# A change to a kernel

A Trainium2 kernel in Tile. Each change is traced through the code before it is run; then its result is given, and at the end why.

## The kernel

This version passes the check below.

~~~python
from collections import deque, namedtuple
from contextlib import ExitStack
import concourse.bass as bass
import concourse.tile as tile
from concourse import mybir
from concourse.bass import ts
from concourse.masks import make_identity
from concourse._compat import with_exitstack
FP = mybir.dt.float32
BF = mybir.dt.bfloat16
I32 = mybir.dt.int32
AF = mybir.ActivationFunctionType
ALU = mybir.AluOpType
AX = mybir.AxisListType
PSUM = bass.MemoryType.PSUM
P = 128
QB = 512
SUPPRESS = 20.0
EPS = 1e-5
Piece = namedtuple("Piece", "run cost shared", defaults=(True,))
def spans(total, step):
    return [(a, min(step, total - a)) for a in range(0, total, step)]
@with_exitstack
def tile_cross_attention_stack(ctx: ExitStack, tc: tile.TileContext, t: dict, out: bass.AP):
    nc = tc.nc
    x, cond = t["x"], t["ctx_2048"]
    _, S, C = x.shape
    _, T, CT = cond.shape
    NQ = S // P
    NC = C // P
    NCT = CT // P
    NB = S // QB
    QT = QB // P
    TCH = spans(T, P)
    NT = len(TCH)
    TBK = spans(T, 512)
    NK = len(TBK)
    TAIL, NTAIL = TBK[-1]
    masked_names = ["L0_xattn_", "L2_xattn_", "L3_xattn_"]
    NP = 22
    const = ctx.enter_context(tc.tile_pool(name="const", bufs=1))
    weights = ctx.enter_context(tc.tile_pool(name="weights", bufs=2))
    heads = ctx.enter_context(tc.tile_pool(name="heads", bufs=2))
    probs = ctx.enter_context(tc.tile_pool(name="probs", bufs=NP))
    work = ctx.enter_context(tc.tile_pool(name="work", bufs=2))
    small = ctx.enter_context(tc.tile_pool(name="small", bufs=2))
    dram = ctx.enter_context(tc.tile_pool(name="dram", bufs=1, space=bass.MemoryType.DRAM))
    ps_o = ctx.enter_context(tc.tile_pool(name="ps_o", bufs=1, space=PSUM))
    ps_m = ctx.enter_context(tc.tile_pool(name="ps_m", bufs=1, space=PSUM))
    scores_pools = ctx.enter_context(ExitStack())
    ident = const.tile([P, P], FP, name="ident")
    make_identity(nc, ident)
    ones = const.tile([P, P], FP, name="ones")
    nc.vector.memset(ones, 1.0)
    class Scores:
        turn = 0
        def by_pairs(self):
            scores_pools.close()
            self.pairs = scores_pools.enter_context(tc.tile_pool(name="ps_s", bufs=2, space=PSUM))
            self.third = scores_pools.enter_context(tc.tile_pool(name="ps_b", bufs=1, space=PSUM))
            self.banks = None
        def singly(self):
            scores_pools.close()
            self.pairs = self.third = None
            self.banks = scores_pools.enter_context(tc.tile_pool(name="ps_t", bufs=6, space=PSUM))
        def pair(self, shape=(2, QB)):
            return self.pairs.tile([P, *shape], FP, name="s")
        def b(self):
            return self.third.tile([P, 2, QB], FP, name="b")
        def heads(self, three):
            if self.banks:
                return [self.banks.tile([P, 1, QB], FP, name="t") for _ in range(2)]
            self.turn += 1
            return [self.b() if three and self.turn % 3 == 0 else self.pair()]
    psum = Scores()
    psum.by_pairs()
    xs = const.tile([P, NB, NC, QB], FP, name="xs")
    x_rows = [probs.tile([P, QT, C], FP, name="p") for _ in range(NB)]
    for b in range(NB):
        nc.scalar.dma_start(
            out=x_rows[b], in_=x[0, ts(b, QB), :].rearrange("(n p) c -> p n c", p=P)
        )
    xT_dram = [dram.tile([NB, P, NC, QB], FP, name=f"xT{l}") for l in range(4)]
    ctxT_dram = dram.tile([P, NCT, T], FP, name="ctxT")
    NL = len(masked_names)
    NTOK = 4 * NL
    def token_numbers():
        idx = const.tile([P, NTOK], I32, name="tok_idx")
        for l, name in enumerate(masked_names):
            for s, which in ((0, "A"), (2, "B")):
                nc.sync.dma_start(
                    out=idx[:, 4 * l + s : 4 * l + s + 2],
                    in_=t[name + "token_indices_" + which]
                    .rearrange("(o s) -> o s", o=1).to_broadcast((P, 2)),
                )
        tok = const.tile([P, NTOK], FP, name="tok")
        nc.vector.tensor_copy(tok, idx)
        wrap = small.tile([P, NTOK], FP, name="wrap", bufs=1)
        nc.vector.tensor_scalar(wrap, tok, 0.0, float(T), ALU.is_lt, ALU.mult)
        nc.vector.tensor_tensor(tok, tok, wrap, ALU.add)
        return tok
    def key_order(tok):
        N = NT + NTAIL
        pos = probs.tile([P, N], FP, name="p")
        nc.gpsimd.iota(
            pos[:, :NT], pattern=[[P, NT]], base=0, channel_multiplier=1,
            allow_small_or_imprecise_dtypes=True,
        )
        nc.gpsimd.iota(
            pos[:, NT:], pattern=[[1, NTAIL]], base=TAIL, channel_multiplier=0,
            allow_small_or_imprecise_dtypes=True,
        )
        square = [P, NTOK, NTOK]
        def across(v):
            return v.rearrange("p (j o) -> p j o", o=1).to_broadcast(square)
        def along(v):
            return v.rearrange("p (o i) -> p o i", o=1).to_broadcast(square)
        before = probs.tile(square, FP, name="p")
        nc.gpsimd.memset(before, 1.0)
        nc.gpsimd.affine_select(
            before, before, pattern=[[1, NTOK], [-1, NTOK]], compare_op=ALU.is_gt, fill=0.0,
            base=0, channel_multiplier=0,
        )
        pair = probs.tile(square, FP, name="p")
        first = const.tile([P, NTOK], FP, name="first")
        keep = small.tile([P, NTOK], FP, name="keep", bufs=1)
        nc.vector.tensor_tensor(pair, across(tok), along(tok), ALU.is_equal)
        nc.vector.tensor_tensor(pair, pair, before, ALU.mult)
        nc.vector.tensor_reduce(first, pair, AX.X, ALU.max)
        nc.vector.tensor_scalar(first, first, 0.0, None, ALU.is_equal)
        nc.vector.scalar_tensor_tensor(first, tok, 0.0, first, ALU.is_ge, ALU.mult)
        nc.vector.scalar_tensor_tensor(first, tok, float(T), first, ALU.is_lt, ALU.mult)
        rank = const.tile([P, NTOK], FP, name="rank")
        nc.vector.tensor_tensor(pair, along(tok), across(tok), ALU.is_lt)
        nc.vector.tensor_tensor(pair, pair, along(first), ALU.mult)
        nc.vector.tensor_reduce(rank, pair, AX.X, ALU.add)
        count = small.tile([P, 1], FP, name="count", bufs=1)
        nc.vector.tensor_reduce(count, first, AX.X, ALU.add)
        where = small.tile([P, NTOK], FP, name="where", bufs=1)
        nc.vector.tensor_tensor(where, tok, rank, ALU.subtract)
        nc.vector.tensor_tensor(where, where, first, ALU.mult)
        nc.vector.tensor_scalar(keep, first, -4.0 * T, 4.0 * T, ALU.mult, ALU.add)
        nc.vector.tensor_tensor(where, where, keep, ALU.add)
        mine = small.tile([P, NTOK], FP, name="mine", bufs=1)
        nc.vector.tensor_tensor(mine, tok, first, ALU.mult)
        wide = [P, N, NTOK]
        def tokens_of(v):
            return v.rearrange("p (o j) -> p o j", o=1).to_broadcast(wide)
        def at_positions(v):
            return v.rearrange("p (n o) -> p n o", o=1).to_broadcast(wide)
        test = probs.tile(wide, FP, name="p")
        src = const.tile([P, N], FP, name="src")
        spec = probs.tile([P, N], FP, name="p")
        place = probs.tile([P, N], FP, name="p")
        nc.vector.tensor_tensor(test, at_positions(pos), tokens_of(where), ALU.is_ge)
        nc.vector.tensor_reduce(src, test, AX.X, ALU.add)
        nc.vector.tensor_tensor(src, src, pos, ALU.add)
        nc.vector.tensor_scalar(place, pos, count, float(T), ALU.add, ALU.subtract)
        nc.vector.scalar_tensor_tensor(src, place, 0.0, src, ALU.is_lt, ALU.mult)
        nc.vector.tensor_tensor(test, at_positions(place), tokens_of(rank), ALU.is_equal)
        nc.vector.tensor_tensor(test, test, tokens_of(mine), ALU.mult)
        nc.vector.tensor_reduce(spec, test, AX.X, ALU.add)
        nc.vector.tensor_tensor(src, src, spec, ALU.add)
        rows = const.tile([P, NT], I32, name="src_rows")
        nc.vector.tensor_copy(rows, src[:, :NT])
        return rows, src[:, NT:]
    def width(c):
        return sum(m for _, m in TCH[c : c + 2])
    def context_slice(c, held):
        a = TCH[c][0]
        n = width(c)
        ct = work.tile([P, NCT, 2 * P], FP, name="ct", bufs=3)
        nc.sync.dma_start(out=ct[:, :, :n], in_=ctxT_dram[:, :, a : a + n])
        held[c] = lambda k: ct[:, k, :n]
    def first_context_slice(i):
        tiles = [probs.tile([P, 2, 512], FP, name="p") for _ in range(NCT // 2)]
        a0, n0 = TBK[i]
        for c in range(4 * i, min(4 * i + 4, NT)):
            a, n = TCH[c]
            rows = probs.tile([P, CT], FP, name="p")
            nc.gpsimd.indirect_dma_start(
                out=rows[:n, :], out_offset=None, in_=cond[0],
                in_offset=bass.IndirectOffsetOnAxis(ap=src_rows[:n, c : c + 1], axis=0),
            )
            pt = psum.pair((NCT, P))
            for k in range(NCT):
                nc.tensor.transpose(pt[:, k, :n], rows[:n, ts(k, P)], ident[:n, :n])
            for k, ct in zip(range(0, NCT, 2), tiles):
                to = ct[:, :, a - a0 : a - a0 + n]
                if k:
                    nc.vector.tensor_copy(to, pt[:, k : k + 2, :n])
                else:
                    nc.scalar.copy(to, pt[:, k : k + 2, :n])
        for k, ct in zip(range(0, NCT, 2), tiles):
            nc.sync.dma_start(out=ctxT_dram[:, k : k + 2, a0 : a0 + n0], in_=ct[:, :, :n0])
        return lambda c, k: tiles[k // 2][
            :, k % 2, TCH[c][0] - a0 : TCH[c][0] - a0 + width(c)
        ]
    RA, RB, RE = 0, 3, 6
    HALVES = (0, 64)
    tail_keys = [const.tile([P, NTAIL], BF, name=f"tail_keys{l}") for l in range(NL)]
    bias_rows = const.tile([P, S], BF, name="bias_rows")
    def three_parts(src, shape, put):
        rest = src
        for i in range(2):
            part = small.tile([P, *shape], BF, name=f"part{i}")
            nc.vector.tensor_copy(part, rest)
            nc.vector.tensor_copy(put(i), part)
            less = small.tile([P, *shape], FP, name=f"less{i}")
            nc.vector.tensor_tensor(less, rest, part, ALU.subtract)
            rest = less
        nc.vector.tensor_copy(put(2), rest)
    def token_rows():
        masks = probs.tile([P, 2, NQ], FP, name="p")
        with nc.allow_non_contiguous_dma(reason="2048 values of a mask, once"):
            nc.sync.dma_start(out=masks[:, 0, :], in_=t["mask_S_fk1"].rearrange("(n p) -> p n", p=P))
            nc.sync.dma_start(out=masks[:, 1, :], in_=t["mask_S_fk0"].rearrange("(n p) -> p n", p=P))
        nc.vector.tensor_scalar(masks, masks, -1.0, 1.0, ALU.mult, ALU.add)
        nc.vector.tensor_scalar(masks, masks, -SUPPRESS, None, ALU.mult)
        bias_cols = probs.tile([P, QT, P], FP, name="p")
        nc.gpsimd.memset(bias_cols, 0.0)
        parts = probs.tile([P, 6, NQ], FP, name="p")
        for m in range(2):
            three_parts(masks[:, m, :], [NQ], lambda i: parts[:, 3 * m + i, :])
        row_of = small.tile([P, 2], FP, name="row_of", bufs=1)
        for j, (r0, r1) in enumerate(((RA, RB), (RB, RE))):
            for h in HALVES:
                nc.vector.tensor_reduce(
                    row_of[h : h + 64, j : j + 1], ident[h : h + 64, h + r0 : h + r1], AX.X, ALU.add
                )
        for b in range(NB):
            for h in HALVES:
                nc.vector.tensor_copy(
                    bias_cols[:, :, h + RA : h + RE],
                    parts[:, :, b * QT : (b + 1) * QT].rearrange("p r q -> p q r"),
                )
            pt = ps_m.tile([P, QT, P], FP, name="pm")
            for q in range(QT):
                nc.tensor.transpose(pt[:, q, :], bias_cols[:, q, :], ident)
            nc.vector.tensor_copy(bias_rows[:, ts(b, QB)], pt.rearrange("p a b -> p (a b)"))
        for l in range(NL):
            marks = probs.tile([P, 2, NTAIL], FP, name="p")
            for to, j in ((0, 0), (1, 2)):
                nc.vector.tensor_scalar(
                    marks[:, to, :], src_tail, tok[:, 4 * l + j : 4 * l + j + 1], None,
                    ALU.is_equal,
                )
                nc.vector.scalar_tensor_tensor(
                    marks[:, to, :], src_tail, tok[:, 4 * l + j + 1 : 4 * l + j + 2],
                    marks[:, to, :], ALU.is_equal, ALU.max,
                )
            only = probs.tile([P, NTAIL], FP, name="p")
            nc.vector.tensor_tensor(only, marks[:, 0, :], marks[:, 1, :], ALU.is_gt)
            nc.vector.tensor_scalar(tail_keys[l], only, row_of[:, 0:1], None, ALU.mult)
            nc.vector.scalar_tensor_tensor(
                tail_keys[l], marks[:, 1, :], row_of[:, 1:2], tail_keys[l], ALU.mult, ALU.add
            )
    bo_of = []
    with nc.allow_non_contiguous_dma(reason="columns of 256 values"):
        for name in masked_names:
            bo_of.append(const.tile([P, NC], FP, name="bo_" + name))
            nc.gpsimd.dma_start(out=bo_of[-1], in_=t[name + "bo"].rearrange("(k p) -> p k", p=P))
    normw = const.tile([P, NC], FP, name="normw")
    with nc.allow_non_contiguous_dma(reason="one column of 256 values"):
        nc.gpsimd.dma_start(out=normw, in_=t["L1_xattn_norm_w"].rearrange("(k p) -> p k", p=P))
    QUARTERS = (0, 32, 64, 96)
    den_rows = const.tile([P, 4], FP, name="den_rows")
    one_row = const.tile([P, 1], FP, name="one_row")
    sel = const.tile([64, 4, 4, 32], FP, name="sel")
    nc.gpsimd.memset(sel, 0.0)
    for h, r in enumerate(QUARTERS):
        nc.gpsimd.tensor_copy(den_rows[:, h : h + 1], ident[:, r + 16 : r + 17])
        nc.gpsimd.tensor_copy(
            sel[:, :, h, :16], ident[:64, :64].rearrange("p (g d) -> p g d", d=16)
        )
    nc.vector.tensor_reduce(one_row, den_rows, AX.X, ALU.add)
    factors = dram.tile([NB, P, QT], FP, name="factors")
    def two_values(v, wv, c, ct):
        f = wv.shape[2]
        chunks = TCH[c : c + 2]
        m = chunks[0][1]
        pv = ps_m.tile([P, QB // P, P], FP, name="pm")
        for d, (_, md) in enumerate(chunks):
            for k in range(NCT):
                nc.tensor.matmul(
                    pv[:md, d, :f], ct(k)[:, d * P : d * P + md], wv[:, k, :],
                    start=(k == 0), stop=(k == NCT - 1),
                )
        nc.scalar.copy(v[:m, c : c + len(chunks), :], pv[:m, : len(chunks), :f])
    class Block:
        pass
    class Masked:
        BLOCKS, HEADS = 8, 2
        SUBS = [(0, 1)]
        def __init__(self, l):
            self.l, self.name = l, masked_names[l]
        def load(self, n):
            u = Block()
            u.layer, u.n = self, n
            u.kT = u.v = None
            u.wq = weights.tile([P, NC, P], FP, name="wq")
            u.wk = weights.tile([P, NCT, P], FP, name="wk", bufs=1)
            u.wv = weights.tile([P, NCT, P], FP, name="wv", bufs=1)
            for to, w in ((u.wq, "Wq"), (u.wk, "Wk"), (u.wv, "Wv")):
                nc.sync.dma_start(
                    out=to,
                    in_=t[self.name + w][:, ts(n, P)].rearrange("(k p) f -> p k f", p=P),
                )
            return u
        def load_wo(self, u):
            u.wo = weights.tile([P, C], FP, name="wo")
            nc.sync.dma_start(out=u.wo, in_=t[self.name + "Wo"][ts(u.n, P), :])
        def projections(self, u):
            def keys(c, ct):
                if u.kT is None:
                    u.kT = heads.tile([P, T], FP, name="kT")
                a, n = TCH[c][0], width(c)
                pk = ps_m.tile([P, QB], FP, name="pm")[:, :n]
                for k in range(NCT):
                    nc.tensor.matmul(pk, u.wk[:, k, :], ct(k), start=(k == 0), stop=(k == NCT - 1))
                nc.scalar.copy(u.kT[:, a : a + n], pk)
            def values(c, ct):
                if u.v is None:
                    u.v = heads.tile([P, NT, P], FP, name="v")
                two_values(u.v, u.wv, c, ct)
            return keys, values
        def own_keys(self, u):
            return []
        def own_values(self, u):
            return []
        def query_pieces(self, unit):
            xt = unit.transposed_x()
            def queries():
                unit.q = heads.tile([P, QB], FP, name="q", bufs=3)
                pq = ps_m.tile([P, QB], FP, name="pm")
                for k in range(NC):
                    nc.tensor.matmul(
                        pq, unit.u.wq[:, k, :], xt[:, k, :], start=(k == 0), stop=(k == NC - 1)
                    )
                nc.scalar.mul(unit.q, pq, 64 ** -0.5)
            return [(7, Piece(queries, 2.0))]
    class Grouped:
        BLOCKS = 4
        SUBS = [(0, 1, 2, 3)]
        name = "L1_xattn_"
        ks = vs = None
        def load(self, n):
            u = Block()
            u.layer, u.n = self, n
            u.kT = u.v = None
            if n == 0:
                self.wk = weights.tile([P, NCT, 64], FP, name="wk", bufs=1)
                self.wv = weights.tile([P, NCT, 64], FP, name="wv", bufs=1)
                for to, w in ((self.wk, "wk"), (self.wv, "wv")):
                    nc.sync.dma_start(
                        out=to, in_=t[self.name + w].rearrange("(k p) f -> p k f", p=P)
                    )
            u.wq = weights.tile([P, NC, 4, 32], FP, name="wq")
            nc.gpsimd.memset(u.wq, 0.0)
            with nc.allow_non_contiguous_dma(reason="16 columns of a head at a time"):
                for k in range(NC):
                    nc.sync.dma_start(
                        out=u.wq[:, k, :, :16],
                        in_=t[self.name + "wq"][ts(k, P), ts(n, 64)].rearrange(
                            "p (h d) -> p h d", d=16
                        ),
                    )
            for k in range(NC):
                nc.gpsimd.tensor_scalar(
                    u.wq[:, k], u.wq[:, k], normw[:, k : k + 1], None, ALU.mult
                )
            return u
        def load_wo(self, u):
            u.wo = weights.tile([P, C], FP, name="wo")
            nc.gpsimd.memset(u.wo, 0.0)
            for h, r in enumerate(QUARTERS):
                nc.sync.dma_start(
                    out=u.wo[r : r + 16, :],
                    in_=t[self.name + "wo"][64 * u.n + 16 * h : 64 * u.n + 16 * h + 16, :],
                )
        def projections(self, u):
            if u.n:
                return None
            def keys(c, ct):
                if self.ks is None:
                    self.ks = heads.tile([64, T], FP, name="ks", bufs=1)
                a, n = TCH[c][0], width(c)
                pk = ps_m.tile([P, QB], FP, name="pm")[:64, :n]
                for k in range(NCT):
                    nc.tensor.matmul(
                        pk, self.wk[:, k, :], ct(k), start=(k == 0), stop=(k == NCT - 1)
                    )
                nc.scalar.copy(self.ks[:, a : a + n], pk)
            def values(c, ct):
                if self.vs is None:
                    self.vs = heads.tile([P, NT, 64], FP, name="vs", bufs=1)
                two_values(self.vs, self.wv, c, ct)
            return keys, values
        def own_keys(self, u):
            def spread(a, n):
                if u.kT is None:
                    u.kT = heads.tile([P, T], FP, name="kT")
                pk = ps_m.tile([P, QB], FP, name="pm")[:, :n]
                nc.tensor.matmul(
                    pk, sel[:, u.n].rearrange("p h d -> p (h d)"), self.ks[:, a : a + n],
                    start=True, stop=True,
                )
                nc.scalar.activation(u.kT[:, a : a + n], pk, AF.Identity, bias=one_row)
            return [Piece(lambda a=a, n=n: spread(a, n), n / 512) for a, n in TBK]
        def own_values(self, u):
            def spread():
                u.v = heads.tile([P, NT, 32], FP, name="v")
                nc.gpsimd.memset(u.v, 0.0)
                nc.gpsimd.memset(u.v[:, :, 16:17], 1.0)
                for c0, n, m in ((0, NT - 1, P), (NT - 1, 1, TCH[-1][1])):
                    nc.gpsimd.tensor_copy(
                        u.v[:m, c0 : c0 + n, :16], self.vs[:m, c0 : c0 + n, ts(u.n, 16)]
                    )
            return [Piece(spread, 0.0)]
        def query_pieces(self, unit):
            xt = unit.transposed_x()
            factor = work.tile([P, QB], FP, name="factor")
            src = factors[unit.b].rearrange("p q -> (p q)").rearrange("(o n) -> o n", o=1)
            nc.sync.dma_start(out=factor, in_=src.to_broadcast((P, QB)))
            def queries():
                unit.q = heads.tile([P, QB], FP, name="q", bufs=3)
                pq = ps_m.tile([P, QB], FP, name="pm")
                for k in range(NC):
                    nc.tensor.matmul(
                        pq, unit.u.wq[:, k].rearrange("p h d -> p (h d)"), xt[:, k, :],
                        start=(k == 0), stop=(k == NC - 1),
                    )
                nc.vector.tensor_tensor(unit.q, pq, factor, ALU.mult)
            return [(7, Piece(queries, 2.0))]
    layers = [Masked(0), Grouped(), Masked(1), Masked(2)]
    def first_x(b):
        pt = psum.pair()
        for k in range(NC):
            for q in range(QT):
                nc.tensor.transpose(pt[:, k, ts(q, P)], x_rows[b][:, q, ts(k, P)], ident)
        nc.scalar.copy(xs[:, b, 0, :], pt[:, 0, :])
        nc.vector.tensor_copy(xs[:, b, 1, :], pt[:, 1, :])
    def keep(l, b):
        nc.sync.dma_start(out=xT_dram[l][b], in_=xs[:, b])
    def norm_factors(l, b):
        held = {}
        def squares():
            held["x"] = work.tile([P, NC, QB], FP, name="xT")
            nc.scalar.activation(held["x"], xs[:, b], AF.Square)
        def rms():
            pt = ps_m.tile([P, QT], FP, name="pm")
            for q in range(QT):
                for k in range(NC):
                    nc.tensor.matmul(
                        pt[:, q : q + 1], held["x"][:, k, columns(q)], ones[:, :1],
                        start=(k == 0), stop=(k == NC - 1),
                    )
            by = small.tile([P, QT], FP, name="rms")
            nc.vector.tensor_scalar(by, pt, 16.0 / C, 16.0 * EPS, ALU.mult, ALU.add)
            nc.scalar.activation(by, by, AF.Sqrt)
            nc.vector.reciprocal(by, by)
            with nc.allow_non_contiguous_dma(reason="512 values, four at a time"):
                nc.sync.dma_start(out=factors[b], in_=by)
        return [
            (9, Piece(lambda: keep(l, b), 0.0)), (9, Piece(squares, 0.0)),
            (10, Piece(rms, 1.5)),
        ]
    def rows_out(b):
        pt = psum.pair((QT, C))
        for q in range(QT):
            for k in range(NC):
                nc.tensor.transpose(pt[:, q, ts(k, P)], xs[:, b, k, ts(q, P)], ident)
        rows = work.tile([P, QT, C], FP, name="ct", bufs=3)
        half = QT // 2
        nc.scalar.copy(rows[:, :half, :], pt[:, :half, :])
        nc.vector.tensor_copy(rows[:, half:, :], pt[:, half:, :])
        for q0 in (0, half):
            nc.sync.dma_start(
                out=out[0, b * QB + q0 * P : b * QB + (q0 + half) * P, :].rearrange(
                    "(n p) c -> p n c", p=P
                ),
                in_=rows[:, q0 : q0 + half, :],
            )
    def columns(q):
        return slice(q, QB, QT)
    def on_all_partitions(cols, to):
        n = cols.shape[1]
        rows = dram.tile([4, P, QT], FP, name="cols", bufs=4)[:n]
        with nc.allow_non_contiguous_dma(reason="1024 values, four at a time"):
            nc.sync.dma_start(out=rows.rearrange("h p q -> p h q"), in_=cols)
        for tile_, heads_ in to:
            src = rows[heads_].rearrange("(o h) p q -> o (h p q)", o=1)
            nc.sync.dma_start(out=tile_, in_=src.to_broadcast(tile_.shape))
    class Unit:
        def __init__(self, l, u, b, sub):
            self.l, self.u, self.b, self.sub = l, u, b, sub
            self.layer = u.layer
            self.pair = self.layer.SUBS[sub]
            self.masked = isinstance(self.layer, Masked)
            self.p = [None] * NT
        def rows(self, h):
            size = P // len(self.pair)
            return slice(size * h, size * h + size)
        def transposed_x(self):
            if self.masked and self.u.n == 0:
                return xs[:, self.b]
            xt = work.tile([P, NC, QB], FP, name="xT")
            nc.sync.dma_start(out=xt, in_=xT_dram[self.l][self.b])
            return xt
        def masked_scores(self, c):
            a, m = TCH[c]
            s = psum.pair()
            for h in range(2):
                r = self.rows(h)
                nc.tensor.matmul(
                    s[:m, h, :], self.u.kT[r, a : a + m], self.q[r, :],
                    start=True, stop=(a != TAIL),
                )
            if a == TAIL:
                for h in range(2):
                    r = self.rows(h)
                    nc.tensor.matmul(
                        s[:m, h, :], tail_keys[self.layer.l][r, :], bias_rows[r, ts(self.b, QB)],
                        start=False, stop=True,
                    )
            p = self.p[c] = probs.tile([P, 2, QB], FP, name="p")
            nc.scalar.copy(p[:m], s[:m])
            if c == 1:
                self.top = work.tile([P, 2, QB], FP, name="top", bufs=1)
                nc.vector.tensor_tensor(self.top, s, self.p[0], ALU.max)
            elif c:
                nc.vector.tensor_tensor(self.top[:m], s[:m], self.top[:m], ALU.max)
        def row_maxima(self, i, h, s):
            full = QT * (NK - 1)
            r = self.rows(h)
            if i < full:
                q, k = divmod(i, NK - 1)
                todo = [(q, *TBK[k], 0)]
            else:
                todo = [(q, TAIL, NTAIL, q * NTAIL) for q in range(QT)]
            for q, a, n, at in todo:
                nc.tensor.matmul(
                    s[:, at : at + n], self.q[r, columns(q)], self.u.kT[r, a : a + n],
                    start=True, stop=True,
                )
                yield
        def row_maximum(self, i, h, s):
            if i == 0 and h == 2:
                self.top = small.tile([P, 4, QT, NK], FP, name="row_top")
            of = slice(h, h + s.shape[1])
            q, k = divmod(i, NK - 1)
            if q < QT:
                nc.vector.tensor_reduce(self.top[:, of, q, k : k + 1], s, AX.X, ALU.max)
            else:
                nc.vector.tensor_reduce(
                    self.top[:, of, :, NK - 1],
                    s[:, :, : QT * NTAIL].rearrange("p h (q k) -> p h q k", k=NTAIL),
                    AX.X, ALU.max,
                )
        def maxima(self):
            ntop = small.tile([P, len(self.pair), QT], FP, name="ntop")
            if self.masked:
                pt = psum.pair((2, QT, P))
                for h in range(2):
                    for q in range(QT):
                        nc.tensor.transpose(pt[:, h, q, :], self.top[:, h, columns(q)], ident)
                nc.vector.tensor_reduce(ntop, pt, AX.X, ALU.max, negate=True)
                self.spread = work.tile([P, 2, QB], FP, name="spread", bufs=1)
                on_all_partitions(
                    ntop, [(self.spread.rearrange("n h q -> n (h q)"), slice(0, 2))]
                )
            else:
                nc.vector.tensor_reduce(ntop, self.top, AX.X, ALU.max, negate=True)
                on_all_partitions(
                    ntop,
                    [(self.q[r + 16 : r + 17, :], slice(h, h + 1)) for h, r in enumerate(QUARTERS)],
                )
        def maxima_spread(self):
            self.less = psum.b()
            nc.scalar.copy(self.less, self.spread)
        def subtract(self, c):
            m = TCH[c][1]
            nc.vector.tensor_tensor(self.p[c][:m], self.p[c][:m], self.less[:m], ALU.add)
        def masked_exp(self, c):
            m = TCH[c][1]
            p = self.p[c]
            nc.scalar.activation(p[:m], p[:m], AF.Exp)
            if c == 0:
                self.sums = work.tile([P, 2, QB], FP, name="sums")
                nc.gpsimd.tensor_copy(self.sums, p)
            else:
                nc.gpsimd.tensor_tensor(self.sums[:m], self.sums[:m], p[:m], ALU.add)
        def scores_again(self, c, h, s):
            a, m = TCH[c]
            r = self.rows(h)
            nc.tensor.matmul(
                s[:m], self.u.kT[r, a : a + m], self.q[r, :], start=True, stop=True
            )
            yield
        def grouped_exp(self, c, h, s):
            m = TCH[c][1]
            if h % 2 == 0:
                p = probs.tile([P, 2, QB], FP, name="p")
                self.p[c] = (self.p[c] or ()) + (p,)
            of = slice(h % 2, h % 2 + s.shape[1])
            nc.scalar.activation(self.p[c][h // 2][:m, of, :], s[:m], AF.Exp)
        def values(self, c, part=None):
            u = self.u
            _, m = TCH[c]
            if c == 0 and not part:
                self.po = ps_o.tile([P, QB], FP, name="po")
            for h in range(len(self.pair)):
                r = self.rows(h)
                if self.masked:
                    to, v, p = self.po[r, :], u.v[:m, c, r], self.p[c][:m, h, :]
                else:
                    at = ts(part, QB // 2)
                    to, v = self.po[r, at], u.v[:m, c, :]
                    p = self.p[c][h // 2][:m, h % 2, at]
                nc.tensor.matmul(
                    to, v, p, start=(c == 0 and not part), stop=(c == NT - 1 and part != 0)
                )
            if c == NT - 1 and part != 0:
                self.oT = work.tile([P, QB], FP, name="oT", bufs=1)
                nc.scalar.copy(self.oT, self.po)
        @property
        def last(self):
            return self.sub == len(self.layer.SUBS) - 1
        def denominators(self):
            rden = small.tile([P, len(self.pair), QT], FP, name="rden")
            if self.masked:
                h = 0
                for pt in psum.heads(False):
                    of = range(h, h + pt.shape[1])
                    pt = pt.rearrange("p h (q k) -> p h q k", k=P)
                    for h in of:
                        for q in range(QT):
                            nc.tensor.transpose(
                                pt[:, h - of[0], q, :], self.sums[:, h, columns(q)], ident
                            )
                    h += 1
                    nc.vector.tensor_reduce(rden[:, of[0] : h, :], pt, AX.X, ALU.add)
                nc.vector.reciprocal(rden, rden)
            else:
                pd = ps_m.tile([P, QT, 4], FP, name="pm")
                for q in range(QT):
                    nc.tensor.matmul(
                        pd[:, q, :], self.oT[:, columns(q)], den_rows, start=True, stop=True
                    )
                nc.vector.reciprocal(rden, pd.rearrange("p q h -> p h q"))
            self.by = work.tile([P, QB], FP, name="by", bufs=1)
            on_all_partitions(
                rden,
                [(self.by[self.rows(h)], slice(h, h + 1)) for h in range(len(self.pair))],
            )
        def divide(self):
            nc.gpsimd.tensor_tensor(self.oT, self.oT, self.by, ALU.mult)
        def project(self):
            k = 0
            for py in psum.heads(False):
                of = range(k, k + py.shape[1])
                for k in of:
                    nc.tensor.matmul(
                        py[:, k - of[0], :], self.u.wo[:, ts(k, P)], self.oT, start=True, stop=True
                    )
                k += 1
                if self.masked and self.u.n == self.layer.BLOCKS - 1:
                    for j in of:
                        bo, to = bo_of[self.layer.l][:, j : j + 1], xs[:, self.b, j, :]
                        nc.vector.scalar_tensor_tensor(
                            to, py[:, j - of[0], :], bo, to, ALU.add, ALU.add
                        )
                else:
                    to = xs[:, self.b, of[0] : k, :]
                    nc.vector.tensor_tensor(to, py, to, ALU.add)
        def finish(self):
            return [
                (3, Piece(self.denominators, 1.0, not self.masked)),
                (5, Piece(self.divide, 0.0)), (8, Piece(self.project, 2.0, False)),
            ]
    blocks = [(l, n) for l, layer in enumerate(layers) for n in range(layer.BLOCKS)]
    tok = token_numbers()
    made = {(0, 0): layers[0].load(0)}
    src_rows, src_tail = key_order(tok)
    units = []
    for i, (l, n) in enumerate(blocks):
        for b in range(NB):
            for sub in range(len(layers[l].SUBS)):
                units.append((i, b, sub))
    of = {}
    def unit_of(k):
        if k not in of:
            i, b, sub = units[k]
            of[k] = Unit(blocks[i][0], made[blocks[i]], b, sub)
        return of[k]
    for b in range(NB):
        first_x(b)
        keep(0, b)
        if b == 0:
            for _, piece in layers[0].query_pieces(unit_of(0)):
                piece.run()
    keys, values = layers[0].projections(made[0, 0])
    for i in range(NK):
        ct = first_context_slice(i)
        for c in range(4 * i, min(4 * i + 4, NT), 2):
            keys(c, lambda k: ct(c, k))
            values(c, lambda k: ct(c, k))
    layers[0].load_wo(made[0, 0])
    class Pieces:
        def __init__(self):
            self.fill, self.later = deque(), deque()
            self.due = {}
            self.credit = 0.0
        def at(self, step, found):
            for steps, piece in found:
                self.due.setdefault(step + steps, []).append(piece)
        def steps(self, steps, share, cost):
            self.credit = max(min(self.credit + share - cost, 2.5), -2.5)
            taken = False
            for step in steps:
                for piece in self.due.pop(step, ()):
                    piece.run()
                    self.credit -= piece.cost
                    taken |= piece.shared
            while self.fill and not taken and self.credit + cost >= self.fill[0].cost / 2:
                piece = self.fill.popleft()
                piece.run()
                self.credit -= piece.cost
                taken = piece.shared
        def release(self):
            self.fill.extend(self.later)
            self.later.clear()
        def flush(self):
            self.release()
            while self.fill:
                self.fill.popleft().run()
        def left(self):
            return sum(piece.cost for queue in (self.fill, self.later) for piece in queue)
    pieces = Pieces()
    def start_block(i):
        if i + 1 == len(blocks):
            return
        l, n = blocks[i + 1]
        layer = layers[l]
        nxt = made[l, n] = layer.load(n)
        loads, held = deque(), {}
        def chunks(make, cost):
            def piece(c):
                make(c, held[c])
                if loads:
                    loads.popleft()()
            loads.extend(lambda c=c: context_slice(c, held) for c in range(0, NT, 2))
            return [Piece(lambda c=c: piece(c), cost(c)) for c in range(0, NT, 2)]
        makers = layer.projections(nxt)
        first, second = [], []
        if makers:
            first = chunks(makers[0], lambda c: width(c) / P)
            second = chunks(makers[1], lambda c: float(len(TCH[c : c + 2])))
            for _ in range(3):
                loads.popleft()()
        first += layer.own_keys(nxt)
        second += layer.own_values(nxt)
        grouped = i and not isinstance(layers[blocks[i - 1][0]], Masked)
        (pieces.later if grouped else pieces.fill).extend(first)
        pieces.later.extend(second)
    def after(k):
        i, b, _ = units[k]
        l, n = blocks[i]
        if n + 1 < layers[l].BLOCKS or not of[k].last:
            return []
        if l + 1 == len(layers):
            return [(9, Piece(lambda: rows_out(b), 1.0))]
        if isinstance(layers[l + 1], Masked):
            return [(9, Piece(lambda: keep(l + 1, b), 0.0))]
        return norm_factors(l + 1, b)
    DELAY, LAG = 5, 2
    N = len(units) * NT
    class Step:
        def __init__(self, step):
            self.step = step
            self.ka, self.ca = divmod(step, NT)
            kb, self.cb = divmod(step - NT - DELAY, NT)
            self.kv, self.cv = divmod(step - NT - DELAY - LAG, NT)
            self.scoring = unit_of(self.ka) if self.ka < len(units) else None
            self.exping = of[kb] if 0 <= kb < len(units) else None
            self.valuing = of[self.kv] if 0 <= self.kv < len(units) else None
        def begin(self):
            if not self.scoring or self.ca:
                return
            i, b, sub = units[self.ka]
            place = b * len(self.scoring.layer.SUBS) + sub
            if place == 0:
                pieces.flush()
                start_block(i)
            if place == 2 and i + 1 < len(blocks):
                layers[blocks[i + 1][0]].load_wo(made[blocks[i + 1]])
        def end(self):
            if self.scoring and self.ca == 5 and self.ka + 1 < len(units):
                ahead = unit_of(self.ka + 1)
                pieces.at(self.step - self.ca, ahead.layer.query_pieces(ahead))
            if self.valuing and self.cv == NT - 1:
                k = self.kv
                pieces.at(self.step, self.valuing.finish() + after(k))
                if units[k + 1 : k + 2] and units[k + 1][0] != units[k][0]:
                    pieces.release()
        def share(self):
            if self.scoring:
                per_block = NB * len(self.scoring.layer.SUBS)
                i, b, sub = units[self.ka]
                left = per_block - (b * len(self.scoring.layer.SUBS) + sub) - self.ca / NT
                own = 7.0 if self.scoring.masked else 5.0
                spent = 1.0 if self.scoring.masked and self.ca == NT - 1 else 0.0
                return (pieces.left() + own * left) / (NT * left), spent
            return 0.0, 0.0
        def grouped(self, three):
            def bank(tiles, j):
                return tiles[j][:, 0, :] if len(tiles) == 2 else tiles[0][:, j, :]
            scoring = self.scoring if self.scoring and not self.scoring.masked else None
            exping = self.exping if self.exping and not self.exping.masked else None
            valuing = self.valuing if self.valuing and not self.valuing.masked else None
            for part in range(2):
                tops = psum.heads(three) if scoring else []
                exps = psum.heads(three) if exping else []
                of_tops, of_exps = 2 * (1 - part), 2 * part
                going = []
                for j in range(2):
                    if tops:
                        going.append(scoring.row_maxima(self.ca, of_tops + j, bank(tops, j)))
                    if exps:
                        going.append(exping.scores_again(self.cb, of_exps + j, bank(exps, j)))
                while going:
                    going = [of_head for of_head in going if next(of_head, going) is None]
                for j, tile_ in enumerate(tops):
                    scoring.row_maximum(self.ca, of_tops + j, tile_)
                for j, tile_ in enumerate(exps):
                    exping.grouped_exp(self.cb, of_exps + j, tile_)
                if valuing:
                    valuing.values(self.cv, part)
    def masked(unit):
        return unit and unit.masked
    for first in range(0, N + NT + DELAY + LAG + 16, 2):
        pair = [Step(first), Step(first + 1)]
        if any(masked(x.scoring) for x in pair):
            if psum.banks:
                psum.by_pairs()
        elif pair[0].exping and not pair[0].exping.masked and not psum.banks:
            psum.singly()
        kn, cn = divmod(first + 2 - NT - DELAY, NT)
        ahead = of[kn] if cn == 0 and 0 <= kn < len(units) and of[kn].masked else None
        three = not ahead and not any(masked(x.exping) for x in pair)
        for x in pair:
            x.begin()
        if first == 4:
            token_rows()
        for x in pair:
            if masked(x.exping):
                if x.cb == 0 and x is pair[1]:
                    x.exping.maxima_spread()
                x.exping.subtract(x.cb)
        for x in pair:
            if masked(x.scoring):
                x.scoring.masked_scores(x.ca)
        ends = all(masked(x.valuing) for x in pair) and pair[0].cv == NT - 1
        if ends:
            pair[0].valuing.values(NT - 1)
        for x in pair:
            if masked(x.exping):
                x.exping.masked_exp(x.cb)
        if ahead:
            ahead.maxima_spread()
        if not ends:
            for x in pair:
                if masked(x.valuing):
                    x.valuing.values(x.cv)
        together = [pair] if masked(pair[0].scoring) and masked(pair[1].exping) else [pair[:1], pair[1:]]
        for some in together:
            for x in some:
                x.grouped(three)
                x.end()
            shares = [x.share() for x in some]
            pieces.steps([x.step for x in some], *map(sum, zip(*shares)))
        if ends:
            pair[1].valuing.values(0)
        for x in pair:
            if x.scoring and x.ca == NT - 1:
                x.scoring.maxima()
    last = {}
    order = mybir.DependencyInfo(mybir.DependencyClass.NoSync, mybir.DependencyReason.DATA)
    for ins in nc.cur_bb.bb.instructions:
        if ins.engine in (nc.tensor.engine, nc.scalar.engine, nc.vector.engine):
            if ins.engine in last:
                tc.add_manual_dep(ins, last[ins.engine].name, order, reason="written order")
            last[ins.engine] = ins
_PARTS = {
    "L0_xattn_": ["Wq", "Wk", "Wv", "Wo", "bo", "token_indices_A", "token_indices_B"],
    "L1_xattn_": ["wq", "wk", "wv", "wo", "norm_w"],
    "L2_xattn_": ["Wq", "Wk", "Wv", "Wo", "bo", "token_indices_A", "token_indices_B"],
    "L3_xattn_": ["Wq", "Wk", "Wv", "Wo", "bo", "token_indices_A", "token_indices_B"],
}
_INS = ["x", "ctx_2048", "mask_S_fk1", "mask_S_fk0"] + [p + n for p, ns in _PARTS.items() for n in ns]
def kernel(**inputs):
    import numpy as _np
    import concourse.bacc as _bacc
    import concourse.tile as _tile
    from concourse import mybir as _mybir
    from concourse.bass_utils import run_bass_kernel_spmd as _run
    nc = _bacc.Bacc("TRN2", target_bir_lowering=False, num_devices=1)
    arrays, aps = {}, {}
    for name in _INS:
        a = _np.ascontiguousarray(inputs[name])
        arrays[f"in_{name}_dram"] = a
        aps[name] = nc.dram_tensor(
            f"in_{name}_dram", a.shape, _mybir.dt.from_np(a.dtype), kind="ExternalInput"
        ).ap()
    shape = arrays["in_x_dram"].shape
    out = nc.dram_tensor("out_0_dram", shape, _mybir.dt.float32, kind="ExternalOutput").ap()
    with _tile.TileContext(nc) as tc:
        tile_cross_attention_stack(tc, aps, out)
    r = _run(nc, [arrays], core_ids=[0])
    return r.results[0]["out_0_dram"]
~~~

## The check

Each version is built for the chip and then run in the instruction-level simulator with its race detector on. The run must end, and the outputs must be finite and agree with the reference within bounds. A version can fail by a data race, a semaphore race, a deadlock, NaN or inf, wrong values, a read of memory that it has not written, or a refusal by the build. The simulator fills memory that was never written with NaN and refuses most reads of bytes that still belong to an earlier tile. Tile gives a tile its slot at its first write; tiles of one tag take their slots in the order in which the code first writes them, while other ready work may be reordered; a deadlock over slots is found when the kernel is built.

## Change 1, to the kernel above

~~~diff
--- before.py
+++ after.py
@@ -338,7 +338,7 @@
                         pq, unit.u.wq[:, k, :], xt[:, k, :], start=(k == 0), stop=(k == NC - 1)
                     )
                 nc.scalar.mul(unit.q, pq, 64 ** -0.5)
-            return [(7, Piece(queries, 2.0))]
+            return [(11, Piece(queries, 2.0))]
     class Grouped:
         BLOCKS = 4
         SUBS = [(0, 1, 2, 3)]
@@ -462,8 +462,8 @@
             with nc.allow_non_contiguous_dma(reason="512 values, four at a time"):
                 nc.sync.dma_start(out=factors[b], in_=by)
         return [
-            (9, Piece(lambda: keep(l, b), 0.0)), (9, Piece(squares, 0.0)),
-            (10, Piece(rms, 1.5)),
+            (11, Piece(lambda: keep(l, b), 0.0)), (11, Piece(squares, 0.0)),
+            (12, Piece(rms, 1.5)),
         ]
     def rows_out(b):
         pt = psum.pair((QT, C))
@@ -674,9 +674,10 @@
                     to = xs[:, self.b, of[0] : k, :]
                     nc.vector.tensor_tensor(to, py, to, ALU.add)
         def finish(self):
+            last = 10 if self.masked else 8
             return [
-                (3, Piece(self.denominators, 1.0, not self.masked)),
-                (5, Piece(self.divide, 0.0)), (8, Piece(self.project, 2.0, False)),
+                (2 if self.masked else 3, Piece(self.denominators, 1.0, not self.masked)),
+                (5, Piece(self.divide, 0.0)), (last, Piece(self.project, 2.0, False)),
             ]
     blocks = [(l, n) for l, layer in enumerate(layers) for n in range(layer.BLOCKS)]
     tok = token_numbers()
@@ -714,19 +715,31 @@
         def at(self, step, found):
             for steps, piece in found:
                 self.due.setdefault(step + steps, []).append(piece)
-        def steps(self, steps, share, cost):
-            self.credit = max(min(self.credit + share - cost, 2.5), -2.5)
-            taken = False
+        def own(self, steps):
+            cost, taken = 0.0, False
             for step in steps:
                 for piece in self.due.pop(step, ()):
                     piece.run()
-                    self.credit -= piece.cost
-                    taken |= piece.shared
-            while self.fill and not taken and self.credit + cost >= self.fill[0].cost / 2:
+                    cost += piece.cost
+                    taken |= piece.shared and piece.cost > 0
+            return cost, taken
+        def pair(self, steps, pairs):
+            cost, taken = self.own(steps)
+            many = len(self.fill) + len(self.later) > pairs
+            while self.fill and not taken and (many or not cost):
+                piece = self.fill.popleft()
+                piece.run()
+                cost += piece.cost
+                taken = piece.shared and piece.cost > 0
+        def steps(self, steps, share):
+            self.credit = max(min(self.credit + share, 2.5), -2.5)
+            cost, taken = self.own(steps)
+            self.credit -= cost
+            while self.fill and not taken and self.credit >= self.fill[0].cost / 2:
                 piece = self.fill.popleft()
                 piece.run()
                 self.credit -= piece.cost
-                taken = piece.shared
+                taken = piece.shared and piece.cost > 0
         def release(self):
             self.fill.extend(self.later)
             self.later.clear()
@@ -769,9 +782,9 @@
         if n + 1 < layers[l].BLOCKS or not of[k].last:
             return []
         if l + 1 == len(layers):
-            return [(9, Piece(lambda: rows_out(b), 1.0))]
+            return [(11, Piece(lambda: rows_out(b), 1.0))]
         if isinstance(layers[l + 1], Masked):
-            return [(9, Piece(lambda: keep(l + 1, b), 0.0))]
+            return [(11, Piece(lambda: keep(l + 1, b), 0.0))]
         return norm_factors(l + 1, b)
     DELAY, LAG = 5, 2
     N = len(units) * NT
@@ -795,7 +808,7 @@
             if place == 2 and i + 1 < len(blocks):
                 layers[blocks[i + 1][0]].load_wo(made[blocks[i + 1]])
         def end(self):
-            if self.scoring and self.ca == 5 and self.ka + 1 < len(units):
+            if self.scoring and self.ca == 7 and self.ka + 1 < len(units):
                 ahead = unit_of(self.ka + 1)
                 pieces.at(self.step - self.ca, ahead.layer.query_pieces(ahead))
             if self.valuing and self.cv == NT - 1:
@@ -803,15 +816,15 @@
                 pieces.at(self.step, self.valuing.finish() + after(k))
                 if units[k + 1 : k + 2] and units[k + 1][0] != units[k][0]:
                     pieces.release()
+        def units_left(self):
+            per_block = NB * len(self.scoring.layer.SUBS)
+            _, b, sub = units[self.ka]
+            return per_block - (b * len(self.scoring.layer.SUBS) + sub) - self.ca / NT
         def share(self):
             if self.scoring:
-                per_block = NB * len(self.scoring.layer.SUBS)
-                i, b, sub = units[self.ka]
-                left = per_block - (b * len(self.scoring.layer.SUBS) + sub) - self.ca / NT
-                own = 7.0 if self.scoring.masked else 5.0
-                spent = 1.0 if self.scoring.masked and self.ca == NT - 1 else 0.0
-                return (pieces.left() + own * left) / (NT * left), spent
-            return 0.0, 0.0
+                left = self.units_left()
+                return (pieces.left() + 5.0 * left) / (NT * left)
+            return 0.0
         def grouped(self, three):
             def bank(tiles, j):
                 return tiles[j][:, 0, :] if len(tiles) == 2 else tiles[0][:, j, :]
@@ -872,13 +885,14 @@
             for x in pair:
                 if masked(x.valuing):
                     x.valuing.values(x.cv)
-        together = [pair] if masked(pair[0].scoring) and masked(pair[1].exping) else [pair[:1], pair[1:]]
-        for some in together:
-            for x in some:
-                x.grouped(three)
-                x.end()
-            shares = [x.share() for x in some]
-            pieces.steps([x.step for x in some], *map(sum, zip(*shares)))
+        together = masked(pair[0].scoring) and masked(pair[1].exping)
+        for x in pair:
+            x.grouped(three)
+            x.end()
+            if not together:
+                pieces.steps([x.step], x.share())
+        if together:
+            pieces.pair([first, first + 1], round(pair[0].units_left() * NT / 2))
         if ends:
             pair[1].valuing.values(0)
         for x in pair:
~~~

### Trace

1. The diff, in order.
   - Masked `query_pieces`: offset 7 becomes 11. Touches tag `pm`, tag `q` (3 slots), `xs` and tag `xT` (2 slots).
   - `norm_factors`: 9, 9, 10 become 11, 11, 12. Touches `xT_dram`, `factors`, `xT` and `pm`.
   - `finish`: for masked units, denominators move from 3 to 2 and project from 8 to 10. Touches `sums`, `by`, `oT`, `wo`, `xs` and scores PSUM.
   - `Pieces`: new `own` and `pair`; `steps` loses `cost`. Touches only the trace order of pieces.
   - `after`: 9 becomes 11 for `rows_out` and `keep`.
   - `end`: queries are registered at `ca == 7` instead of 5. Touches the `xT` and `factor` DMAs.
   - `units_left` and `share`: arithmetic only.
   - Main loop: `pieces.pair` when `together`, otherwise one `pieces.steps` per step.

2. Sizes. `row_maximum` needs `NT = 4*(NK-1)+1`. A masked `p` written at step c is read by `values` at c+NT+7, and a pair writes two before its own values, so NT+9 slots are used. NP = 22 then fits NT = 13 exactly; the shape itself is not printed, so 13 is an inference. Unit k scores at 13k..13k+12, exponentiates at 13k+18..13k+30 and multiplies values at 13k+20..13k+32. DELAY and LAG are unchanged, so the life of `p` is too.

3. Is a masked query traced before its scores? It is registered at 13k+7 for step 13k+11. Scores of unit k+1 start at 13k+13. If the pair is (13k+10, 13k+11), it ends before (13k+12, 13k+13). If it is (13k+11, 13k+12), the next pair starts the unit. `masked_scores` comes first in a pair, yet in both parities the query lies in an earlier pair.

4. Grouped queries keep offset 7 and are now registered at `ca == 7`, hence due at the very step in hand. Could the entry be missed? In both branches `x.end()` precedes `own`, which does `self.due.pop(step, ())`. In `pair` both ends run first and then both steps are popped. None is lost. The transfer has less lead, which costs time only.

5. Who writes what these queries read? At layer 0 to layer 1, let k be the last-block unit for b. Registration is at 13k+32: project at 42, `keep` and squares at 43, rms and the `factors` write at 44 (relative to 13k). The grouped unit for that b is k+4, and its `xt` and `factor` DMAs are traced at 39+7 = 46. Steps 44 and 46 are never in one pair. Inside 42..44, `own` walks steps ascending and lists in order, so project precedes keep, and squares precede rms. The margin is 2, and the write is traced first, so Tile orders the read after it.

6. Into a masked layer from a grouped one: project at 40, `keep` at 43. Unit k+4 has `u.n == 0` and reads `xs[:, self.b]` at 39+11 = 50. Later blocks read `xT_dram` a whole block later. The next write of that `xs` part is unit k+4's own project at 52+42 for a masked unit. Between masked layers project is at 42, still before 50.

7. Slots around `finish`. `sums` gets its last add at 13k+30; denominators read it at 34, and slot reuse comes at 44. `by` is written at 34, used at 37, and rewritten for the next unit at 47 or 48. `oT` (one slot) is read by project at 42, while the next is written at 45. Were project at 12 or more, the single slot could matter, since a pair traces its masked values before its pieces; at 10 project is traced in an earlier pair.

8. `wo` has 2 slots. Block i+1's load is traced at place 2 of block i, step 13k+39 with k the last unit of block i-1, yet that unit's project now stands at 42. Can this deadlock? The write waits for the old tile's release, which depends on project. Project needs `wo` of block i-1 and `oT`, neither of which needs the new `wo`. The written-order edges cover only `nc.tensor.engine, nc.scalar.engine, nc.vector.engine`; the load is on sync, with a Pool memset in the grouped case, so other ready work may go past. No cycle forms.

9. `q` (3 slots): a grouped q lives to 13k+30. q of k+3 is written at 13k+33 for a grouped unit, or at 13k+37 for a masked one. Both are after 30. `xT` (2 slots): squares live at 43..44, while query tiles live at 7..11 of a unit; 43 is offset 4, so they do not pile up.

10. `pair`: does it break order or starve? `fill` is popped from the left, so keys before values and `loads.popleft()` stay in sequence with `held`. 14 chunk pieces meet 26 pairs; leftovers go through `pieces.flush()` in `begin`, before `masked_scores`. A zero-cost piece leaves `taken` false and the queue shrinks, so the loop ends. `many` may make one pair run project and a fill piece; project uses scores PSUM and the fill uses `pm`, each used and evacuated in trace order. At a pair whose first step opens a block, a first keys piece may write `kT` of block i+1; block i-1's masked scores are already traced, and a grouped i-1 sends them to `later`. That `later` is released only after its last values.

11. PSUM pools. `singly` starts once grouped exping begins, at 13k+31 or 13k+32, so denominators at 34 and project at 42 take two banks through `psum.heads(False)`, whose branches handle either shape. `rows_out` calls `psum.pair`, but only in the last masked layer, where pairs are open. The banks stay 1+1+4+2 or 1+1+6, that is 8.

12. The tail. The last unit's `rows_out` falls at N-13+32+11 = N+30; the loop covers steps to N+35. There `scoring` is None, so `together` is false, `share` returns 0.0 and `own` still runs. `units_left` is reached only with a scoring unit, and `round` gets a positive float. No caller of the three-argument `steps` remains.

13. Weighing. No new operand or tile is introduced, only moved trace points, and every moved read still follows its writer. The riskiest are the grouped `factor` read at 46 against rms at 44, closed by `(12, Piece(rms, 1.5))`, and the longer wait for `wo`, closed by the ordering loop leaving sync and Pool free. The forecast is a pass; the remaining doubt is the inferred NT and the scheduler's treatment of the longer waits.

Verdict before the run: it passes the check (chance of passing: 88 in 100).

### Result

The version passed the check. It also gave the right result on a Trainium2 chip.

## Why change 1 passed

A near version produced NaN or inf:

~~~text
NonfiniteError: factors_133 has 65536 nan elements, 100%
~~~

From that version to this one:

~~~diff
--- before.py
+++ after.py
@@ -809,5 +809,5 @@
                 layers[blocks[i + 1][0]].load_wo(made[blocks[i + 1]])
         def end(self):
-            if self.scoring and self.ca == 5 and self.ka + 1 < len(units):
+            if self.scoring and self.ca == 7 and self.ka + 1 < len(units):
                 ahead = unit_of(self.ka + 1)
                 pieces.at(self.step - self.ca, ahead.layer.query_pieces(ahead))
~~~

The change moves `rms` to registration+12. For NT = 13 and a last-block layer-0 unit k, registration is at 13k+32, so `rms`, which writes `factors[b]`, is traced at 13k+44. The first-block grouped unit with the same b is k+4. Its `query_pieces` traces the broadcast DMA from `factors` inside `x.end()`, while k+3 scores, at 13k+39+`ca`. With `self.ca == 7` that is 13k+46, in a later pair than 13k+44, so Tile sees write, then read.

The near version has `ca == 5`: the read falls at 13k+44. In both branches of the loop `x.end()` comes before `own`, so the read is traced before the write. Tile follows traced order and reads a DRAM tile nobody has filled. For k = 28, b = 0, both land in step 408. The message fits: `factors_133`, 65536 elements = 128 partitions × 512 values of the broadcast, 100% NaN. That this is the b = 0 read is likely; the message names no instruction.

The kernel before the change also had `ca == 5`, but `rms` at +10, hence 13k+42, two steps earlier than the read. The rule, that a dependency follows the order in which accesses are traced, comes from the code with Tile's access tracking; the message confirms it.

The trace in hindsight. The forecast was right. Step 5 decided it, with 44 for `rms` against 46 for the read, a margin of 2. Step 4 supplied the other half: `x.end()` precedes `own`.

Step 13 is false where it says the read is "closed by `(12, Piece(rms, 1.5))`". That entry moves the write later, from 42 to 44; `self.ca == 7` closes the read by moving it from 44 to 46. Step 4 saw in the later registration only lost lead ("costs time only") and did not name this protection.

NT = 13 in step 2 was an inference. The two runs support it: with `rms` at +12, `ca == 5` fails only for NT up to 14 (at 14 read and write share a pair), `ca == 7` passes only for NT above 12, and NT must be 4(NK-1)+1. Step 13's doubt about the scheduler is settled for `wo`, the case of step 8: the build found no deadlock.

To carry over. When a software pipeline's offsets move, compute for each DRAM round trip the step at which the write is traced and the step at which the read is traced, including the order inside one step, because Tile cannot order a read after a write that is traced later.
